# Pacing of the embedding-row gathers on the GpSimd queue from the second batch tile on

A Trainium2 kernel in raw Bass, reviewed for correctness before it was run.

## The reference

~~~python
import numpy as np
import jax
import jax.numpy as jnp
def _softmax(x, axis=-1):
    return jax.nn.softmax(x, axis=axis)
def _gelu(x):
    return jax.nn.gelu(x, approximate=True)
def _silu(x):
    return jax.nn.silu(x)
def _sigmoid(x):
    return jax.nn.sigmoid(x)
def _layernorm(x, axis=-1, eps=1e-05):
    m = jnp.mean(x, axis=axis, keepdims=True)
    v = jnp.var(x, axis=axis, keepdims=True)
    return (x - m) / jnp.sqrt(v + eps)
def _scatter_add(tgt, idx, src, axis=0):
    return tgt.at[idx].add(src)
def _segment_sum(src, seg, n):
    return jax.ops.segment_sum(src, seg, n)
kernel_name = 'mk_dlrm_tower_d1_rec_r8_303dd6'
def setup_inputs(seed: int=0):
    np.random.seed(seed)
    _w = jnp.asarray
    def _rec_inputs():
        import jax
        import jax.numpy as jnp
        _tk = jax.random.key(seed)
        dense_ctx = jax.random.normal(jax.random.fold_in(_tk, 190), (1024, 16), jnp.float32)
        ids = jnp.stack([jax.random.randint(jax.random.fold_in(_tk, 200 + f), (1024,), 0, v, jnp.int32) for f, v in enumerate([12500, 125000, 1000, 12500, 12500, 125000, 12500, 125000, 1000, 1000, 1000, 1000, 1250, 1000, 1250, 12500, 1250, 1000, 12500, 1250, 12500, 12500, 1250, 1000, 1250, 1250, 1000, 1000, 1000, 1000, 1000, 1000])], axis=1)
        tbl_0 = 0.05 * jax.random.normal(jax.random.fold_in(_tk, 500 + 0), (12500, 64), jnp.float32)
        tbl_1 = 0.05 * jax.random.normal(jax.random.fold_in(_tk, 500 + 1), (125000, 64), jnp.float32)
        tbl_2 = 0.05 * jax.random.normal(jax.random.fold_in(_tk, 500 + 2), (1000, 64), jnp.float32)
        tbl_3 = 0.05 * jax.random.normal(jax.random.fold_in(_tk, 500 + 3), (12500, 64), jnp.float32)
        tbl_4 = 0.05 * jax.random.normal(jax.random.fold_in(_tk, 500 + 4), (12500, 64), jnp.float32)
        tbl_5 = 0.05 * jax.random.normal(jax.random.fold_in(_tk, 500 + 5), (125000, 64), jnp.float32)
        tbl_6 = 0.05 * jax.random.normal(jax.random.fold_in(_tk, 500 + 6), (12500, 64), jnp.float32)
        tbl_7 = 0.05 * jax.random.normal(jax.random.fold_in(_tk, 500 + 7), (125000, 64), jnp.float32)
        tbl_8 = 0.05 * jax.random.normal(jax.random.fold_in(_tk, 500 + 8), (1000, 64), jnp.float32)
        tbl_9 = 0.05 * jax.random.normal(jax.random.fold_in(_tk, 500 + 9), (1000, 64), jnp.float32)
        tbl_10 = 0.05 * jax.random.normal(jax.random.fold_in(_tk, 500 + 10), (1000, 64), jnp.float32)
        tbl_11 = 0.05 * jax.random.normal(jax.random.fold_in(_tk, 500 + 11), (1000, 64), jnp.float32)
        tbl_12 = 0.05 * jax.random.normal(jax.random.fold_in(_tk, 500 + 12), (1250, 64), jnp.float32)
        tbl_13 = 0.05 * jax.random.normal(jax.random.fold_in(_tk, 500 + 13), (1000, 64), jnp.float32)
        tbl_14 = 0.05 * jax.random.normal(jax.random.fold_in(_tk, 500 + 14), (1250, 64), jnp.float32)
        tbl_15 = 0.05 * jax.random.normal(jax.random.fold_in(_tk, 500 + 15), (12500, 64), jnp.float32)
        tbl_16 = 0.05 * jax.random.normal(jax.random.fold_in(_tk, 500 + 16), (1250, 64), jnp.float32)
        tbl_17 = 0.05 * jax.random.normal(jax.random.fold_in(_tk, 500 + 17), (1000, 64), jnp.float32)
        tbl_18 = 0.05 * jax.random.normal(jax.random.fold_in(_tk, 500 + 18), (12500, 64), jnp.float32)
        tbl_19 = 0.05 * jax.random.normal(jax.random.fold_in(_tk, 500 + 19), (1250, 64), jnp.float32)
        tbl_20 = 0.05 * jax.random.normal(jax.random.fold_in(_tk, 500 + 20), (12500, 64), jnp.float32)
        tbl_21 = 0.05 * jax.random.normal(jax.random.fold_in(_tk, 500 + 21), (12500, 64), jnp.float32)
        tbl_22 = 0.05 * jax.random.normal(jax.random.fold_in(_tk, 500 + 22), (1250, 64), jnp.float32)
        tbl_23 = 0.05 * jax.random.normal(jax.random.fold_in(_tk, 500 + 23), (1000, 64), jnp.float32)
        tbl_24 = 0.05 * jax.random.normal(jax.random.fold_in(_tk, 500 + 24), (1250, 64), jnp.float32)
        tbl_25 = 0.05 * jax.random.normal(jax.random.fold_in(_tk, 500 + 25), (1250, 64), jnp.float32)
        tbl_26 = 0.05 * jax.random.normal(jax.random.fold_in(_tk, 500 + 26), (1000, 64), jnp.float32)
        tbl_27 = 0.05 * jax.random.normal(jax.random.fold_in(_tk, 500 + 27), (1000, 64), jnp.float32)
        tbl_28 = 0.05 * jax.random.normal(jax.random.fold_in(_tk, 500 + 28), (1000, 64), jnp.float32)
        tbl_29 = 0.05 * jax.random.normal(jax.random.fold_in(_tk, 500 + 29), (1000, 64), jnp.float32)
        tbl_30 = 0.05 * jax.random.normal(jax.random.fold_in(_tk, 500 + 30), (1000, 64), jnp.float32)
        tbl_31 = 0.05 * jax.random.normal(jax.random.fold_in(_tk, 500 + 31), (1000, 64), jnp.float32)
        _rk = jax.random.fold_in(_tk, 7)
        W_top1 = 0.0441942 * jax.random.normal(jax.random.fold_in(_tk, 801), (512, 512), jnp.float32)
        W_top2 = 0.0441942 * jax.random.normal(jax.random.fold_in(_tk, 802), (512, 256), jnp.float32)
        W_top3 = 0.0625 * jax.random.normal(jax.random.fold_in(_tk, 803), (256, 1), jnp.float32)
        b_top1 = jnp.zeros((512,), jnp.float32)
        b_top2 = jnp.zeros((256,), jnp.float32)
        return (dense_ctx, ids, tbl_0, tbl_1, tbl_2, tbl_3, tbl_4, tbl_5, tbl_6, tbl_7, tbl_8, tbl_9, tbl_10, tbl_11, tbl_12, tbl_13, tbl_14, tbl_15, tbl_16, tbl_17, tbl_18, tbl_19, tbl_20, tbl_21, tbl_22, tbl_23, tbl_24, tbl_25, tbl_26, tbl_27, tbl_28, tbl_29, tbl_30, tbl_31, W_top1, b_top1, W_top2, b_top2, W_top3)
    dense_ctx, ids, tbl_0, tbl_1, tbl_2, tbl_3, tbl_4, tbl_5, tbl_6, tbl_7, tbl_8, tbl_9, tbl_10, tbl_11, tbl_12, tbl_13, tbl_14, tbl_15, tbl_16, tbl_17, tbl_18, tbl_19, tbl_20, tbl_21, tbl_22, tbl_23, tbl_24, tbl_25, tbl_26, tbl_27, tbl_28, tbl_29, tbl_30, tbl_31, W_top1, b_top1, W_top2, b_top2, W_top3 = _rec_inputs()
    def _L0_rec_setup():
        import jax, jax.numpy as jnp
        import numpy as np
        B = 256
        NUM_FIELDS = 32
        EMBED = 64
        P = NUM_FIELDS * (NUM_FIELDS - 1) // 2
        _ROW, _COL = np.triu_indices(NUM_FIELDS, k=1)
        ROW_IDX = jnp.asarray(_ROW, dtype=jnp.int32)
        COL_IDX = jnp.asarray(_COL, dtype=jnp.int32)
        key = jax.random.key(seed)
        k1, k2 = jax.random.split(key)
        emb_inputs = jax.random.normal(k1, (B, NUM_FIELDS, EMBED), dtype=jnp.float32)
        fan_in = P * EMBED
        fan_out = EMBED
        std = float(np.sqrt(2.0 / (fan_in + fan_out)))
        kernel = jax.random.normal(k2, (EMBED, P, EMBED), dtype=jnp.float32) * std
        return {'emb_inputs': emb_inputs, 'kernel': kernel}
    _L0_rec_all = _L0_rec_setup()
    _L0_rec_in = {k: v for k, v in _L0_rec_all.items() if k in ('kernel',)}
    del _L0_rec_all
    return {'dense_ctx': dense_ctx, 'ids': ids, 'tbl_0': tbl_0, 'tbl_1': tbl_1, 'tbl_2': tbl_2, 'tbl_3': tbl_3, 'tbl_4': tbl_4, 'tbl_5': tbl_5, 'tbl_6': tbl_6, 'tbl_7': tbl_7, 'tbl_8': tbl_8, 'tbl_9': tbl_9, 'tbl_10': tbl_10, 'tbl_11': tbl_11, 'tbl_12': tbl_12, 'tbl_13': tbl_13, 'tbl_14': tbl_14, 'tbl_15': tbl_15, 'tbl_16': tbl_16, 'tbl_17': tbl_17, 'tbl_18': tbl_18, 'tbl_19': tbl_19, 'tbl_20': tbl_20, 'tbl_21': tbl_21, 'tbl_22': tbl_22, 'tbl_23': tbl_23, 'tbl_24': tbl_24, 'tbl_25': tbl_25, 'tbl_26': tbl_26, 'tbl_27': tbl_27, 'tbl_28': tbl_28, 'tbl_29': tbl_29, 'tbl_30': tbl_30, 'tbl_31': tbl_31, 'W_top1': W_top1, 'b_top1': b_top1, 'W_top2': W_top2, 'b_top2': b_top2, 'W_top3': W_top3, 'L0_rec_kernel': _L0_rec_in['kernel']}
def reference(dense_ctx, ids, tbl_0, tbl_1, tbl_2, tbl_3, tbl_4, tbl_5, tbl_6, tbl_7, tbl_8, tbl_9, tbl_10, tbl_11, tbl_12, tbl_13, tbl_14, tbl_15, tbl_16, tbl_17, tbl_18, tbl_19, tbl_20, tbl_21, tbl_22, tbl_23, tbl_24, tbl_25, tbl_26, tbl_27, tbl_28, tbl_29, tbl_30, tbl_31, W_top1, b_top1, W_top2, b_top2, W_top3, L0_rec_kernel):
    import jax
    import jax.numpy as jnp
    def _L0_rec_ref(emb_inputs, kernel):
        import jax, jax.numpy as jnp
        import numpy as np
        B = 256
        NUM_FIELDS = 32
        EMBED = 64
        P = NUM_FIELDS * (NUM_FIELDS - 1) // 2
        _ROW, _COL = np.triu_indices(NUM_FIELDS, k=1)
        ROW_IDX = jnp.asarray(_ROW, dtype=jnp.int32)
        COL_IDX = jnp.asarray(_COL, dtype=jnp.int32)
        p = emb_inputs[:, ROW_IDX]
        q = emb_inputs[:, COL_IDX]
        return jnp.einsum('bne,hne,bnh->bn', p, kernel, q)
    e = jnp.stack([tbl_0[ids[:, 0]], tbl_1[ids[:, 1]], tbl_2[ids[:, 2]], tbl_3[ids[:, 3]], tbl_4[ids[:, 4]], tbl_5[ids[:, 5]], tbl_6[ids[:, 6]], tbl_7[ids[:, 7]], tbl_8[ids[:, 8]], tbl_9[ids[:, 9]], tbl_10[ids[:, 10]], tbl_11[ids[:, 11]], tbl_12[ids[:, 12]], tbl_13[ids[:, 13]], tbl_14[ids[:, 14]], tbl_15[ids[:, 15]], tbl_16[ids[:, 16]], tbl_17[ids[:, 17]], tbl_18[ids[:, 18]], tbl_19[ids[:, 19]], tbl_20[ids[:, 20]], tbl_21[ids[:, 21]], tbl_22[ids[:, 22]], tbl_23[ids[:, 23]], tbl_24[ids[:, 24]], tbl_25[ids[:, 25]], tbl_26[ids[:, 26]], tbl_27[ids[:, 27]], tbl_28[ids[:, 28]], tbl_29[ids[:, 29]], tbl_30[ids[:, 30]], tbl_31[ids[:, 31]]], axis=1)
    z = _L0_rec_ref(e, L0_rec_kernel)
    z = z.reshape(z.shape[0], -1)
    h = jnp.concatenate([z, dense_ctx], axis=1)
    h = jnp.maximum(h @ W_top1 + b_top1, 0.0)
    h = jnp.maximum(h @ W_top2 + b_top2, 0.0)
    y = h @ W_top3
    return y
_drawn_inputs = setup_inputs
def setup_inputs(seed=0):
    import zlib
    import numpy as np
    out = dict(_drawn_inputs(seed))
    spreads = {'b_top1': (0.0, 0.1), 'b_top2': (0.0, 0.1)}
    factors = {'tbl_0': 8.0,
     'tbl_1': 8.0,
     'tbl_2': 8.0,
     'tbl_3': 8.0,
     'tbl_4': 8.0,
     'tbl_5': 8.0,
     'tbl_6': 8.0,
     'tbl_7': 8.0,
     'tbl_8': 8.0,
     'tbl_9': 8.0,
     'tbl_10': 8.0,
     'tbl_11': 8.0,
     'tbl_12': 8.0,
     'tbl_13': 8.0,
     'tbl_14': 8.0,
     'tbl_15': 8.0,
     'tbl_16': 8.0,
     'tbl_17': 8.0,
     'tbl_18': 8.0,
     'tbl_19': 8.0,
     'tbl_20': 8.0,
     'tbl_21': 8.0,
     'tbl_22': 8.0,
     'tbl_23': 8.0,
     'tbl_24': 8.0,
     'tbl_25': 8.0,
     'tbl_26': 8.0,
     'tbl_27': 8.0,
     'tbl_28': 8.0,
     'tbl_29': 8.0,
     'tbl_30': 8.0,
     'tbl_31': 8.0,
     'L0_rec_kernel': 8.0}
    for name, (base, spread) in spreads.items():
        noise = np.random.default_rng([zlib.crc32(name.encode()), seed]).standard_normal(out[name].shape)
        drawn = base * np.exp(spread * noise) if base else spread * noise
        out[name] = jnp.asarray(drawn.astype(out[name].dtype))
    for name, factor in factors.items():
        out[name] = (out[name] * factor).astype(out[name].dtype)
    return out
~~~

## The kernel before

This version passed the check below.

~~~python
from contextlib import ExitStack
from dataclasses import dataclass
import numpy as np
import concourse.bass as bass
from concourse import mybir
F32 = mybir.dt.float32
I32 = mybir.dt.int32
ALU = mybir.AluOpType
ACT = mybir.ActivationFunctionType
AX_X = mybir.AxisListType.X
P = 128
FIELDS = 32
EMBED = 64
BATCH = 1024
DENSE = 16
HID1, HID2 = 512, 256
TILES = BATCH // P
PAIRS = FIELDS * (FIELDS - 1) // 2
HALVES = 2
SLOTS = 8
BANK = SLOTS * EMBED
GROUPS = 4
GROUP = FIELDS // GROUPS
GROUP_PAIRS = GROUP // 2
@dataclass(frozen=True)
class Work:
    lower: tuple
    upper: tuple
    products: tuple
    slots: int = SLOTS
    def pieces(self):
        both = [(0, *p) for p in self.lower], [(1, *p) for p in self.upper]
        return [p for k in range(2) for side in both for p in side[k:k + 1]]
def full(m, c):
    return Work(((m, 0, SLOTS),), ((m, 0, SLOTS),), ((0, SLOTS, SLOTS * c, SLOTS * c),))
def own_first(g):
    m, f = GROUP_PAIRS * g, GROUP * g
    return Work(((m + 1, 0, 3), (m + 2, 3, 4)), ((m + 1, 0, 2), (m + 2, 2, 5)),
                ((0, 2, f, f), (2, 1, f + 3, f + 4), (3, 4, f, f)), 7)
def own_last(g):
    m, f = GROUP_PAIRS * g, GROUP * g
    return Work(((m, 0, 1), (m + 3, 1, 6)), ((m + 3, 0, 7),), ((0, 1, f + 1, f + 6), (1, 6, f, f)), 7)
def plan_blocks():
    def fulls(m):
        return [full(m, c) for c in range(m // GROUP_PAIRS)]
    blocks = [
        own_first(0), own_last(0), *fulls(4), *fulls(5), *fulls(6), own_first(1), *fulls(7), own_last(1),
        *fulls(8), *fulls(9), *fulls(10), own_first(2), *fulls(11), own_last(2),
        *fulls(12), *fulls(13), *fulls(14), own_first(3), *fulls(15)[:2], own_last(3), *fulls(15)[2:]]
    order = "SSTTTSSSTSTTTSST" "TSTTSTSSSTTSSTST"
    plan = list(zip(blocks, [kind == "T" for kind in order], strict=True))
    assert all(len(b.products) == 1 for b, turned in plan if turned)
    return plan
PLAN = plan_blocks()
BLOCKS = [b for b, _ in PLAN]
TURNED = [t for _, t in PLAN]
NB = len(BLOCKS)
NT = sum(TURNED)
NS = NB - NT
K_AT = [EMBED * sum(b.slots for b in BLOCKS[:n]) for n in range(NB + 1)]
T_INDEX = [sum(TURNED[:n]) for n in range(NB)]
S_INDEX = [n - T_INDEX[n] for n in range(NB)]
STRAIGHT_AT = [n for n in range(NB) if not TURNED[n]]
TURNED_AT = [n for n in range(NB) if TURNED[n]]
FIRST_PARTS = [(0, 4), (4, 6), (6, 8), (8, 10), (10, 12), (12, 14), (14, 16)]
SECOND_PARTS = [(0, 4), (4, 8), (8, 12), (12, 16)]
PARTS = [(0, 8), (8, 12), (12, 16)]
def parts_of(t):
    return (FIRST_PARTS, SECOND_PARTS)[t] if t < 2 else PARTS
def part_of(parts, n):
    return next(p for p, (_, stop) in enumerate(parts) if max(piece[0] for piece in BLOCKS[n].lower) < stop)
LOW = SLOTS // 2
ON_DVE = 4
USLOTS = 3
SRING = 8
H0S = 3
YS = 2
TRING = 13
EMBS = 2
GATHER_AT = [
    ("u", 9), ("u", 10), ("u", 12), ("mlp", 2), ("u", 13), ("u", 14), ("u", 15), ("u", 17), ("u", 18), ("mlp", 4),
    ("u", 19), ("u", 21), ("u", 22), ("pick", 0), ("pick", 3), ("u", 24), ("u", 26), ("pick", 4), ("pick", 7),
    ("u", 28), ("u", 29), ("u", 31), ("pick", 10)]
OWN_GATHER_AT = [
    ("u", 0), ("u", 1), ("u", 3), ("pick", 15), ("u", 4), ("u", 5), ("u", 6), ("u", 8), ("mlp", 0)]
FIRST_GATHERS = {10: ("turn", 0), 12: ("u", 0), 14: ("u", 1), 16: ("turn", 1), 18: ("u", 2), 20: ("u", 3),
                 21: ("turn", 2), 22: ("u", 4), 23: ("u", 5), 24: ("u", 6), 25: ("turn", 3), 26: ("u", 7),
                 27: ("u", 8), 28: ("u", 9), 29: ("turn", 4), 30: ("u", 10), 31: ("u", 11)}
SECOND_GATHERS = [
    ("u", 12), ("u", 13), ("u", 14), ("u", 15), ("turn", 5), ("u", 16), ("u", 17), ("u", 18), ("u", 19), ("u", 20),
    ("turn", 6), ("u", 21), ("u", 22), ("u", 24), ("u", 25), ("pick", 1), ("u", 26), ("u", 27), ("pick", 5),
    ("u", 28), ("u", 29), ("u", 30), ("u", 31)]
assert len(GATHER_AT) + len(OWN_GATHER_AT) == FIELDS and len(SECOND_GATHERS) == len(GATHER_AT)
def gather_step(t, f):
    early = f < len(GATHER_AT)
    tile, step = (t - 1, GATHER_AT[f]) if early else (t, OWN_GATHER_AT[f - len(GATHER_AT)])
    return tile, step
def places(n):
    b = BLOCKS[n]
    found = []
    for half, side in enumerate((b.lower, b.upper)):
        with_k = {at + d: 2 * m + half for m, at, w in side for d in range(w)}
        other = {p[0] + d: p[2 + half] + d for p in b.products for d in range(p[1])}
        found += [(half * SLOTS + s, with_k[s], other[s]) for s in range(b.slots)]
    return found
def act_slots(n):
    return [s for s, _, _ in places(n)][:HALVES * BLOCKS[n].slots - ON_DVE]
ACT_COLUMN = [sum(len(act_slots(k)) for k in range(n) if not TURNED[k]) for n in range(NB)]
ON_ACT = sum(len(act_slots(n)) for n in range(NB) if not TURNED[n])
STRAIGHT = ON_ACT + NS * ON_DVE
S_CHUNKS = (STRAIGHT + DENSE) // P
T_CHUNKS = NT * HALVES * SLOTS // P
DIRECT_FROM = 3
PHASES_AT = {7: 0, 9: 1, 10: 2, 12: 3, 17: 4, 19: 5}
RELU_AT = {0: (10, 0), 1: (17, 0)}
PHASES = len(PHASES_AT)
DIRECT_TO = RELU_AT[1][0] + (RELU_AT[1][1] > 0)
FIRST_DIRECT = ACT_COLUMN[DIRECT_FROM]
STOP_DIRECT = ACT_COLUMN[DIRECT_TO]
LAST_STRAIGHT = max(n for n in range(NB) if not TURNED[n])
LAST_ON_ACT = BLOCKS[LAST_STRAIGHT].slots
LAST_SHARED = ACT_COLUMN[LAST_STRAIGHT] + LAST_ON_ACT
CHUNKS = S_CHUNKS + T_CHUNKS
QUAD = 32
PICK = T_CHUNKS * P
assert (STRAIGHT + DENSE) % P == 0 and (NT * HALVES * SLOTS) % P == 0 and CHUNKS == 4
def sum_place(b, half, d):
    return d % T_CHUNKS, QUAD * (half * HALVES + d // T_CHUNKS), b
def pair_row(i, j):
    i, j = min(i, j), max(i, j)
    return i * (2 * FIELDS - i - 1) // 2 + j - i - 1
def w1_rows():
    rows = [None] * (T_CHUNKS * P)
    for n in range(NB):
        if TURNED[n]:
            for s, j, i in places(n):
                chunk, quad, place = sum_place(T_INDEX[n], s // SLOTS, s % SLOTS // 2)
                rows[chunk * P + quad + 2 * place + s % 2] = pair_row(i, j)
    straight = [n for n in range(NB) if not TURNED[n]]
    rows += [pair_row(i, j) for n in straight for s, i, j in places(n) if s in act_slots(n)]
    rows += [pair_row(i, j) for n in straight for s, i, j in places(n) if s not in act_slots(n)]
    return rows + list(range(PAIRS, PAIRS + DENSE))
K_PER_LOAD = 2
K_WITH_PART = [4, 6, 8, 10, 12, 14, 16]
FIRST_TURN_AT = {0: 0, 2: 1, 4: 2, 7: 3, 10: 4, 16: 5, 21: 6}
EARLY_TURN_AT = 27
FIRST_EARLY_TURN_AT = 28
SECOND_TURN_AT = {0: 1, 5: 2, 12: 3}
TURN_AT = {4: 1, 12: 2}
def own_turns(t):
    return SECOND_TURN_AT if t == 1 else TURN_AT
def early_turn(t, n):
    return t + 1 < TILES and n == (EARLY_TURN_AT if t else FIRST_EARLY_TURN_AT)
def slot_uses():
    uses = []
    for t in range(TILES):
        for n in range(NB):
            if t == 0 and n in FIRST_TURN_AT:
                uses.append(("turn", 0, FIRST_TURN_AT[n]))
            uses.append(("u", t, n))
            if t > 0 and n in own_turns(t):
                uses.append(("turn", t, own_turns(t)[n]))
            if early_turn(t, n):
                uses.append(("turn", t + 1, 0))
    return uses
SLOT_USE = {use: at for at, use in enumerate(slot_uses())}
def used(t, n):
    return SLOT_USE["u", t, n] + 1
def turned(t, n):
    return SLOT_USE["turn", t, part_of(parts_of(t), n)] + 1
assert all(turned(t, n) < used(t, n) for t in range(TILES) for n in range(NB))
PORTION = NT // 4
LATE_SPREAD_AT, SUMS_AT, LATE_SUMS_AT, SPREAD_AT = 4, 23, 27, 31
SPREAD_COPY_AT, LOGIT_COPY_AT = (4, 9), (21, 6)
LAST_SPREAD_AT = 29
PICKS_AT = [SUMS_AT, LATE_SUMS_AT, SPREAD_AT, LATE_SPREAD_AT]
STEPS = 3
LOGIT = CHUNKS - 1
def build(nc, ids, tables, k_pairs, dense, w1, b1, w2, b2, w3, ident, pick, out):
    with ExitStack() as ctx:
        def sb(name, shape, dt=F32):
            return ctx.enter_context(nc.sbuf_tensor(name, shape, dt))
        def sem(name):
            return ctx.enter_context(nc.semaphore(name))
        k_sb = sb("k_sb", [P, K_AT[NB]])
        emb = [sb(f"emb{u}", [P, FIELDS * EMBED]) for u in range(EMBS)]
        emb_t = [sb(f"emb_t{u}", [P, FIELDS // 2, P]) for u in range(2)]
        prod_s = sb("prod_s", [P, SRING * HALVES * BANK])
        prod_t = [sb(f"prod_t{s}", [P, HALVES * BANK]) for s in range(TRING)]
        h0 = [sb(f"h0_{t}", [P, STRAIGHT + DENSE]) for t in range(H0S)]
        h0_t = sb("h0_t", [P, CHUNKS, P])
        h1_t = sb("h1_t", [P, 4, P])
        h2_t = sb("h2_t", [P, 2, P])
        y_row = sb("y_row", [1, YS * P])
        w1_sb = sb("w1_sb", [P, 4, HID1])
        w2_sb = sb("w2_sb", [P, 4, HID2])
        w3_sb = sb("w3_sb", [P, 2])
        b1_sb = sb("b1_sb", [P, 4])
        b2_sb = sb("b2_sb", [P, 2])
        id_sb = sb("id_sb", [P, P])
        pick_sb = sb("pick_sb", [P, 62])
        ids_sb = sb("ids_sb", [P, TILES, FIELDS], I32)
        u_ps = [ctx.enter_context(nc.psum_tensor(f"u_ps{s}", [P, HALVES * BANK], F32)) for s in range(USLOTS)]
        side_ps = ctx.enter_context(nc.psum_tensor("side_ps", [P, 4, P], F32))
        acc_ps = ctx.enter_context(nc.psum_tensor("acc_ps", [P, 4, P], F32))
        mlp_ps = [side_ps[:, :2], acc_ps[:, 2:]]
        first_ids_loaded = sem("first_ids_loaded")
        ids_loaded = sem("ids_loaded")
        id_loaded = sem("id_loaded")
        pick_loaded = sem("pick_loaded")
        weights_loaded = sem("weights_loaded")
        dense_loaded = [sem(f"dense_loaded{b}") for b in range(H0S)]
        first_gathered = [sem(f"first_gathered{p}") for p in range(len(FIRST_PARTS))]
        second_gathered = [sem(f"second_gathered{p}") for p in range(len(SECOND_PARTS))]
        gathered = [[sem(f"gathered{b}_{p}") for p in range(len(PARTS))] for b in range(EMBS)]
        k_loaded = [sem(f"k_loaded{c}") for c in range(K_WITH_PART[-1])]
        slot_filled = sem("slot_filled")
        slot_emptied = sem("slot_emptied")
        summed_v = sem("summed_v")
        summed_a = sem("summed_a")
        acc_copied = sem("acc_copied")
        picked = sem("picked")
        side_spread = sem("side_spread")
        mlp_part = sem("mlp_part")
        acc_emptied = sem("acc_emptied")
        logit_mm = sem("logit_mm")
        side_copied = sem("side_copied")
        last_turned = sem("last_turned")
        last_copied = sem("last_copied")
        last_h1_mm = sem("last_h1_mm")
        last_h1_a = sem("last_h1_a")
        last_h1_v = sem("last_h1_v")
        last_h2_mm = sem("last_h2_mm")
        last_h2_a = sem("last_h2_a")
        last_h2_v = sem("last_h2_v")
        y_copied = sem("y_copied")
        stored = [sem(f"stored{b}") for b in range(YS)]
        last = TILES - 1
        h1_ps = [u_ps[SLOT_USE["u", last, n] % USLOTS][:, half * BANK:half * BANK + P]
                 for n in (NB - 3, NB - 2) for half in range(2)]
        h2_ps = [u_ps[SLOT_USE["u", last, NB - 1] % USLOTS][:, half * BANK:half * BANK + P] for half in range(2)]
        spread_ps = acc_ps[:, 4 - S_CHUNKS:]
        acc = acc_ps[:].rearrange("p c b -> p (c b)")
        def buffer(t, n):
            at = (t * NS + S_INDEX[n]) % SRING
            return prod_s[:, at * HALVES * BANK:(at + 1) * HALVES * BANK]
        block = ctx.enter_context(nc.Block())
        @block.gpsimd
        def _(pool):
            pool.wait_ge(first_ids_loaded, 16)
            for t in range(TILES):
                if t == 1:
                    pool.wait_ge(ids_loaded, 16)
                for f in range(FIELDS):
                    part = next(p for p, (_, stop) in enumerate(parts_of(t)) if f < 2 * stop)
                    arrived = (first_gathered, second_gathered)[t][part] if t < 2 else gathered[t % EMBS][part]
                    if t == 0 and f in FIRST_GATHERS or t == 1 and f < len(SECOND_GATHERS):
                        kind, at = SECOND_GATHERS[f] if t else FIRST_GATHERS[f]
                        if kind == "pick":
                            pool.wait_ge(picked, at + 1)
                        else:
                            pool.wait_ge(slot_emptied, SLOT_USE[kind, 0, at] + 1)
                    elif t > 0:
                        tile, (kind, at) = gather_step(t, f)
                        if kind == "u":
                            pool.wait_ge(slot_filled, used(tile, at))
                        elif kind == "pick":
                            of = tile - 1 if at >= 3 * PORTION else tile
                            pool.wait_ge(picked, of * NT + at + 1)
                        else:
                            pool.wait_ge(mlp_part, (tile - 1) * PHASES + at + 1)
                    nc.gpsimd.indirect_dma_start(
                        emb[t % EMBS][:, f * EMBED:(f + 1) * EMBED], None, tables[f],
                        bass.IndirectOffsetOnAxis(ap=ids_sb[:, t, f:f + 1], axis=0),
                    ).then_inc(arrived, 16)
        @block.sync
        def _(sp):
            by_tile = ids.rearrange("(t p) f -> p t f", p=P)
            sp.dma_start(ids_sb[:, 0], by_tile[:, 0]).then_inc(first_ids_loaded, 16)
            sp.dma_start(id_sb[:], ident).then_inc(id_loaded, 16)
            sp.dma_start(ids_sb[:, 1:], by_tile[:, 1:]).then_inc(ids_loaded, 16)
            c = 0
            for p, stop in enumerate(K_WITH_PART):
                while c < stop:
                    if c == 1 or (c > 1 and c == K_WITH_PART[p - 1]):
                        first, last = FIRST_PARTS[p]
                        sp.wait_ge(first_gathered[p], 16 * 2 * (last - first))
                    cols = slice(K_AT[c * K_PER_LOAD], K_AT[min((c + 1) * K_PER_LOAD, NB)])
                    sp.dma_start(k_sb[:, cols], k_pairs[:, cols]).then_inc(k_loaded[c], 16)
                    c += 1
            sp.dma_start(pick_sb[:], pick).then_inc(pick_loaded, 16)
            def load_dense(t):
                sp.dma_start(h0[t % H0S][:, STRAIGHT:], dense[bass.ts(t, P), :]).then_inc(dense_loaded[t % H0S], 16)
            for t in range(H0S):
                load_dense(t)
            sp.dma_start(w1_sb[:], w1.rearrange("(c p) n -> p c n", p=P)).then_inc(weights_loaded, 16)
            sp.dma_start(w2_sb[:], w2.rearrange("(c p) n -> p c n", p=P)).then_inc(weights_loaded, 16)
            sp.dma_start(w3_sb[:], w3).then_inc(weights_loaded, 16)
            sp.dma_start(b1_sb[:], b1).then_inc(weights_loaded, 16)
            sp.dma_start(b2_sb[:], b2).then_inc(weights_loaded, 16)
            for t in range(TILES):
                sp.wait_ge(y_copied, t + 1)
                sp.dma_start(out[:, bass.ts(t, P)], y_row[:, bass.ts(t % YS, P)]).then_inc(stored[t % YS], 16)
                if t + H0S < TILES:
                    load_dense(t + H0S)
            for b in range(YS):
                sp.wait_ge(stored[b], 16 * (TILES // YS))
        @block.scalar
        def _(act):
            def sum_block(t, n, first, stop):
                act.wait_ge(slot_emptied, used(t, n))
                product = buffer(t, n)
                here = act_slots(n)[:LAST_ON_ACT] if (t, n) == (last, LAST_STRAIGHT) else act_slots(n)
                for at in range(first, min(stop, len(here))):
                    slot = product[:, here[at] * EMBED:(here[at] + 1) * EMBED]
                    column = ACT_COLUMN[n] + at
                    to = h0[t % H0S] if DIRECT_FROM <= n < DIRECT_TO else acc
                    done = nc.scalar.activation(slot, slot, ACT.Copy, accum_out=to[:, column:column + 1])
                    if at == len(here) - 1:
                        done.then_inc(summed_a, 1)
            def empty_acc(t):
                act.wait_ge(summed_a, t * NS + S_INDEX[DIRECT_FROM])
                nc.scalar.activation(h0[t % H0S][:, :FIRST_DIRECT], acc[:, :FIRST_DIRECT], ACT.Copy).then_inc(acc_emptied, 1)
            def copy_acc(t):
                act.wait_ge(summed_a, (t + 1) * NS)
                stop = ON_ACT if t < last else LAST_SHARED
                nc.scalar.activation(h0[t % H0S][:, STOP_DIRECT:stop], acc[:, STOP_DIRECT:stop], ACT.Copy).then_inc(acc_copied, 1)
            def copy_spread(t):
                act.wait_ge(side_spread, t + 1)
                nc.scalar.activation(h0_t[:], side_ps[:], ACT.Copy).then_inc(side_copied, 1)
            def hidden1(t):
                act.wait_ge(mlp_part, PHASES * t + 4)
                for m in range(4):
                    done = nc.scalar.activation(h1_t[:, m], mlp_ps[m // 2][:, m % 2], ACT.Relu, bias=b1_sb[:, m:m + 1])
                done.then_inc(side_copied, 1)
            def hidden2(t):
                act.wait_ge(mlp_part, PHASES * t + 6)
                for m in range(2):
                    done = nc.scalar.activation(h2_t[:, m], mlp_ps[m][:, 0], ACT.Relu, bias=b2_sb[:, m:m + 1])
                done.then_inc(side_copied, 1)
            def copy_logit(t):
                act.wait_ge(logit_mm, t + 1)
                if t + 1 < TILES:
                    act.wait_ge(picked, (t + 1) * NT + PORTION)
                if t >= YS:
                    act.wait_ge(stored[t % YS], 16 * (t // YS))
                nc.scalar.activation(y_row[:, bass.ts(t % YS, P)], side_ps[0:1, LOGIT], ACT.Copy).then_inc(y_copied, 1)
            for t in range(TILES):
                if t == 1:
                    act.wait_ge(weights_loaded, 80)
                for n in range(NB):
                    if n == DIRECT_FROM:
                        empty_acc(t)
                    begun = 0
                    for step, (at, sums) in ((copy_logit, LOGIT_COPY_AT), (copy_spread, SPREAD_COPY_AT),
                                             (hidden1, RELU_AT[0]), (hidden2, RELU_AT[1])):
                        if t > 0 and at == n:
                            if not TURNED[n] and sums > begun:
                                sum_block(t, n, begun, sums)
                                begun = sums
                            step(t - 1)
                    if not TURNED[n]:
                        sum_block(t, n, begun, HALVES * SLOTS)
                    if t > 0 and n == 0:
                        copy_acc(t - 1)
            copy_acc(last)
            act.wait_ge(picked, TILES * NT)
            nc.scalar.activation(h0_t[:, :T_CHUNKS], side_ps[:, :T_CHUNKS], ACT.Copy).then_inc(last_copied, 1)
            act.wait_ge(last_turned, 1)
            nc.scalar.activation(h0_t[:, T_CHUNKS:], spread_ps, ACT.Copy).then_inc(last_copied, 1)
            for m in (0, 2):
                act.wait_ge(last_h1_mm, m + 1)
                nc.scalar.activation(h1_t[:, m], h1_ps[m], ACT.Relu, bias=b1_sb[:, m:m + 1]).then_inc(last_h1_a, 1)
            act.wait_ge(last_h2_mm, 1)
            nc.scalar.activation(h2_t[:, 0], h2_ps[0], ACT.Relu, bias=b2_sb[:, 0:1]).then_inc(last_h2_a, 1)
            copy_logit(last)
        @block.vector
        def _(dve):
            def copy_turned(t, part):
                at = SLOT_USE["turn", t, part]
                dve.wait_ge(slot_filled, at + 1)
                first, last = parts_of(t)[part]
                turned_half = u_ps[at % USLOTS][:].rearrange("p (h m b) -> p m h b", h=HALVES, b=P // 2)
                nc.vector.tensor_copy(emb_t[t % 2][:, first:last, :].rearrange("p m (h b) -> p m h b", h=HALVES),
                                      turned_half[:, :last - first]).then_inc(slot_emptied, 1)
            def multiply(t, n):
                at = SLOT_USE["u", t, n]
                dve.wait_ge(slot_filled, at + 1)
                u = u_ps[at % USLOTS][:].rearrange("p (h x) -> p h x", h=HALVES)
                if TURNED[n]:
                    at = t * NT + T_INDEX[n]
                    (_, _, i0, _), = BLOCKS[n].products
                    low = emb_t[t % 2][:, i0 // 2:i0 // 2 + LOW, :].rearrange("p k b -> p (k b)")
                    done = nc.vector.tensor_tensor(
                        prod_t[at % TRING][:].rearrange("p (h x) -> p h x", h=HALVES), u,
                        low.unsqueeze(1).to_broadcast([P, HALVES, BANK]), ALU.mult)
                else:
                    at = t * NS + S_INDEX[n]
                    if at >= SRING:
                        dve.wait_ge(summed_a, at - SRING + 1)
                    product = buffer(t, n).rearrange("p (h x) -> p h x", h=HALVES)
                    by_field = emb[t % EMBS][:].rearrange("p (f e) -> p f e", e=EMBED)
                    for s, w, lower, upper in BLOCKS[n].products:
                        cols = slice(s * EMBED, (s + w) * EMBED)
                        if lower == upper:
                            low = emb[t % EMBS][:, lower * EMBED:(lower + w) * EMBED]
                            low = low.unsqueeze(1).to_broadcast([P, HALVES, w * EMBED])
                        else:
                            low = by_field[:, lower:upper + 1:upper - lower]
                        done = nc.vector.tensor_tensor(product[:, :, cols], u[:, :, cols], low, ALU.mult)
                done.then_inc(slot_emptied, 1)
            def sum_two(t, k):
                first, second = STRAIGHT_AT[k], STRAIGHT_AT[k + 1]
                dve.wait_ge(slot_emptied, used(t, second))
                if (t, second) == (last, LAST_STRAIGHT):
                    upper = buffer(t, second)[:, BANK:BANK + (ON_ACT - LAST_SHARED) * EMBED]
                    nc.vector.tensor_reduce(h0[t % H0S][:, LAST_SHARED:ON_ACT],
                                            upper.rearrange("p (n e) -> p n e", e=EMBED), AX_X, ALU.add)
                step = HALVES * BANK + (BLOCKS[second].slots - BLOCKS[first].slots) * EMBED
                start = (t * NS + k) % SRING * HALVES * BANK + (SLOTS + BLOCKS[first].slots - ON_DVE) * EMBED
                column = ON_ACT + k * ON_DVE
                nc.vector.tensor_reduce(h0[t % H0S][:, column:column + 2 * ON_DVE].rearrange("p (k n) -> p k n", k=2),
                                        two_runs(start, step), AX_X, ALU.add).then_inc(summed_v, 1)
            def two_runs(start, step):
                both = prod_s[:, start:start + 2 * step] if start + 2 * step <= SRING * HALVES * BANK else None
                if both is None:
                    both = prod_s[:, start + ON_DVE * EMBED - step:start + ON_DVE * EMBED + step]
                    return both.rearrange("p (k x) -> p k x", k=2)[:, :, step - ON_DVE * EMBED:].rearrange(
                        "p k (n e) -> p k n e", e=EMBED)
                return both.rearrange("p (k x) -> p k x", k=2)[:, :, :ON_DVE * EMBED].rearrange(
                    "p k (n e) -> p k n e", e=EMBED)
            for t in range(TILES):
                for n in range(NB):
                    if t == 0 and n in FIRST_TURN_AT:
                        copy_turned(0, FIRST_TURN_AT[n])
                    multiply(t, n)
                    if t > 0 and n in own_turns(t):
                        copy_turned(t, own_turns(t)[n])
                    if early_turn(t, n):
                        copy_turned(t + 1, 0)
                    if n > 0 and not TURNED[n - 1] and S_INDEX[n - 1] % 2 == 1:
                        sum_two(t, S_INDEX[n - 1] - 1)
                if not TURNED[NB - 1]:
                    sum_two(t, NS - 2)
            dve.wait_ge(weights_loaded, 80)
            for m in (1, 3):
                dve.wait_ge(last_h1_mm, m + 1)
                nc.vector.tensor_scalar(h1_t[:, m], h1_ps[m], b1_sb[:, m:m + 1], 0.0, ALU.add, ALU.max,
                                        ).then_inc(last_h1_v, 1)
            dve.wait_ge(last_h2_mm, 2)
            nc.vector.tensor_scalar(h2_t[:, 1], h2_ps[1], b2_sb[:, 1:2], 0.0, ALU.add, ALU.max).then_inc(last_h2_v, 1)
        @block.tensor
        def _(pe):
            def slot_free(at):
                if at >= USLOTS:
                    pe.wait_ge(slot_emptied, at - USLOTS + 1)
                return u_ps[at % USLOTS]
            def turn_part(t, part):
                first, stop = parts_of(t)[part]
                if t < 2:
                    pe.wait_ge((first_gathered, second_gathered)[t][part], 16 * 2 * (stop - first))
                else:
                    pe.wait_ge(gathered[t % EMBS][part], 16 * 2 * (stop - first) * (t // EMBS))
                u = slot_free(SLOT_USE["turn", t, part])
                for m in range(first, stop):
                    for half in range(HALVES):
                        rows = slice(half * P // 2, (half + 1) * P // 2)
                        at = half * BANK + (m - first) * P // 2
                        done = nc.tensor.transpose(u[:, at:at + P // 2],
                                                   emb[t % EMBS][rows, 2 * m * EMBED:(2 * m + 2) * EMBED],
                                                   id_sb[rows, rows])
                done.then_inc(slot_filled, 1)
            def block_u(t, n):
                at = SLOT_USE["u", t, n]
                if turned(t, n) > at - USLOTS + 1:
                    pe.wait_ge(slot_emptied, turned(t, n))
                u = slot_free(at)
                if t == 0:
                    pe.wait_ge(k_loaded[n // K_PER_LOAD], 16)
                if TURNED[n]:
                    (m, _, _), = BLOCKS[n].lower
                    for d in range(LOW):
                        for half in range(HALVES):
                            rows = slice(half * EMBED, (half + 1) * EMBED)
                            done = nc.tensor.matmul(
                                u[:, half * BANK + d * P:half * BANK + (d + 1) * P],
                                k_sb[rows, K_AT[n] + d * P:K_AT[n] + (d + 1) * P],
                                emb_t[t % 2][rows, m], start=True, stop=True)
                else:
                    for half, m, s, w in BLOCKS[n].pieces():
                        rows = slice(half * EMBED, (half + 1) * EMBED)
                        done = nc.tensor.matmul(
                            u[:, half * BANK + s * EMBED:half * BANK + (s + w) * EMBED], emb_t[t % 2][rows, m],
                            k_sb[rows, K_AT[n] + s * EMBED:K_AT[n] + (s + w) * EMBED], start=True, stop=True)
                done.then_inc(slot_filled, 1)
            def pick_sums(t, first, stop):
                for b in range(first, stop):
                    at = t * NT + b
                    pe.wait_ge(slot_emptied, used(t, TURNED_AT[b]))
                    for half in range(HALVES):
                        for d in range(0, LOW, T_CHUNKS):
                            _, quad, place = sum_place(b, half, d)
                            cols = slice(half * BANK + d * P, half * BANK + d * P + PICK)
                            done = nc.tensor.matmul(
                                side_ps[quad:quad + QUAD, :T_CHUNKS].rearrange("p c b -> p (c b)"),
                                pick_sb[:, 30 - 2 * place:62 - 2 * place], prod_t[at % TRING][:, cols],
                                start=(b == 0), stop=(b == NT - 1))
                    done.then_inc(picked, 1)
            def sums(t):
                if t > 0:
                    logit(t - 1)
                pick_sums(t, 0, PORTION)
            def late_sums(t):
                if t > 0:
                    pe.wait_ge(y_copied, t)
                pick_sums(t, PORTION, 2 * PORTION)
            def late_spread(t):
                pick_sums(t, 3 * PORTION, NT)
                spread_straight(t, side_ps[:, T_CHUNKS:]).then_inc(side_spread, 1)
            def spread_straight(t, to):
                pe.wait_ge(dense_loaded[t % H0S], 16 * (t // H0S + 1))
                pe.wait_ge(summed_v, (t + 1) * NS // 2)
                pe.wait_ge(acc_copied, t + 1)
                for c in range(S_CHUNKS):
                    done = nc.tensor.transpose(to[:, c], h0[t % H0S][:, c * P:(c + 1) * P], id_sb[:])
                return done
            def layer(to, weights, x, swapped, m0, m1):
                for c in range(4):
                    for half, m in enumerate((m1, m0) if swapped else (m0, m1)):
                        rows = slice(half * P // 2, (half + 1) * P // 2)
                        done = nc.tensor.matmul(to[m], weights[rows, c, m * P:(m + 1) * P], x[rows, c],
                                                start=(not swapped and c == 0), stop=(swapped and c == 3))
                done.then_inc(mlp_part, 1)
            def hidden(t, phase):
                if phase == 0:
                    pe.wait_ge(side_copied, STEPS * t + 1)
                    pe.wait_ge(acc_emptied, t + 2)
                elif phase == 4:
                    pe.wait_ge(side_copied, STEPS * t + 2)
                else:
                    pe.wait_ge(mlp_part, PHASES * t + phase)
                pair, swapped = phase // 2, phase % 2 == 1
                if pair < 2:
                    layer([mlp_ps[m // 2][:, m % 2] for m in range(4)], w1_sb, h0_t, swapped, pair, pair + 2)
                else:
                    layer([mlp_ps[m][:, 0] for m in range(2)], w2_sb, h1_t, swapped, 0, 1)
            def logit(t):
                pe.wait_ge(side_copied, STEPS * t + 3)
                logit_sums().then_inc(logit_mm, 1)
            def logit_sums():
                for c in range(2):
                    done = nc.tensor.matmul(side_ps[0:1, LOGIT], w3_sb[:, c:c + 1], h2_t[:, c],
                                            start=(c == 0), stop=(c == 1))
                return done
            def last_hidden1(m, first, stop):
                for c in range(first, stop):
                    done = nc.tensor.matmul(h1_ps[m], w1_sb[:, c, m * P:(m + 1) * P], h0_t[:, c],
                                            start=(c == 0), stop=(c == CHUNKS - 1))
                return done
            def last_hidden2():
                pe.wait_ge(slot_emptied, used(last, NB - 1))
                for c in range(4):
                    if c % 2 == 0:
                        pe.wait_ge(last_h1_a, c // 2 + 1)
                    else:
                        pe.wait_ge(last_h1_v, c // 2 + 1)
                    for m in range(2):
                        done = nc.tensor.matmul(h2_ps[m], w2_sb[:, c, m * P:(m + 1) * P], h1_t[:, c],
                                                start=(c == 0), stop=(c == 3))
                        if c == 3:
                            done.then_inc(last_h2_mm, 1)
            pe.wait_ge(id_loaded, 16)
            for t in range(TILES):
                if t == 1:
                    pe.wait_ge(weights_loaded, 80)
                for n in range(NB):
                    if t == 0 and n in FIRST_TURN_AT:
                        turn_part(0, FIRST_TURN_AT[n])
                    block_u(t, n)
                    if t > 0:
                        if n == LATE_SPREAD_AT:
                            late_spread(t - 1)
                        if n in own_turns(t):
                            turn_part(t, own_turns(t)[n])
                        if n in PHASES_AT:
                            hidden(t - 1, PHASES_AT[n])
                    if n == SUMS_AT:
                        if t == 0:
                            pe.wait_ge(pick_loaded, 16)
                        sums(t)
                    if n == LATE_SUMS_AT:
                        late_sums(t)
                    if early_turn(t, n):
                        turn_part(t + 1, 0)
                    if n == (SPREAD_AT if t + 1 < TILES else LAST_SPREAD_AT):
                        pick_sums(t, 2 * PORTION, 3 * PORTION)
            pick_sums(last, 3 * PORTION, NT - 1)
            pick_sums(last, NT - 1, NT)
            spread_straight(last, spread_ps).then_inc(last_turned, 1)
            pe.wait_ge(slot_emptied, used(last, NB - 2))
            pe.wait_ge(last_copied, 1)
            for m in range(4):
                last_hidden1(m, 0, T_CHUNKS)
            pe.wait_ge(last_copied, 2)
            for m in range(4):
                last_hidden1(m, T_CHUNKS, CHUNKS).then_inc(last_h1_mm, 1)
            last_hidden2()
            pe.wait_ge(last_h2_a, 1)
            pe.wait_ge(last_h2_v, 1)
            logit_sums().then_inc(logit_mm, 1)
def by_partition(v):
    return np.ascontiguousarray(np.asarray(v).reshape(-1, P).T)
def k_by_block(k):
    blocks = np.empty((HALVES * EMBED, K_AT[NB]), k.dtype)
    for n in range(NB):
        for s, with_k, other in places(n):
            pair = k[:, pair_row(with_k, other)]
            half, at = s // SLOTS, K_AT[n] + s % SLOTS * EMBED
            blocks[half * EMBED:(half + 1) * EMBED, at:at + EMBED] = pair if with_k > other else pair.T
    return blocks
def kernel(**inputs):
    import concourse.bacc as bacc
    from concourse.bass_utils import run_bass_kernel_spmd
    pick = np.zeros((P, 62), np.float32)
    pick[:EMBED, 30] = 1
    pick[EMBED:, 31] = 1
    arrays = {
        "ids": np.asarray(inputs["ids"]),
        "k_pairs": np.ascontiguousarray(k_by_block(np.asarray(inputs["L0_rec_kernel"]))),
        "dense": np.asarray(inputs["dense_ctx"]),
        "w1": np.asarray(inputs["W_top1"])[w1_rows()],
        "b1": by_partition(inputs["b_top1"]),
        "w2": np.asarray(inputs["W_top2"]),
        "b2": by_partition(inputs["b_top2"]),
        "w3": by_partition(inputs["W_top3"]),
        "ident": np.eye(P, dtype=np.float32),
        "pick": pick,
    }
    for f in range(FIELDS):
        arrays[f"tbl_{f}"] = np.asarray(inputs[f"tbl_{f}"])
    nc = bacc.Bacc("TRN2", target_bir_lowering=False, num_devices=1)
    ap = {n: nc.dram_tensor(n, a.shape, mybir.dt.from_np(a.dtype), kind="ExternalInput").ap()
          for n, a in arrays.items()}
    out = nc.dram_tensor("out", (1, BATCH), F32, kind="ExternalOutput").ap()
    build(nc, ap["ids"], [ap[f"tbl_{f}"] for f in range(FIELDS)], ap["k_pairs"], ap["dense"],
          ap["w1"], ap["b1"], ap["w2"], ap["b2"], ap["w3"], ap["ident"], ap["pick"], out)
    r = run_bass_kernel_spmd(nc, [arrays], core_ids=[0])
    return r.results[0]["out"].reshape(BATCH, 1)
~~~

## The change

The kernel prefetches the next batch tile's 32 embedding gathers while the current tile computes. Previously, from tile 2 on and for the last nine fields of tile 1, each gather waited for its own milestone on the tensor engine. From tile 2 on, the change replaces these milestones with one wait, on the vector engine having emptied block `THIRD_FROM` of the preceding tile. A small GpSimd memset into a private column of `pause` precedes each gather and spaces them out. Tile 1 keeps its `SECOND_GATHERS` schedule for 23 fields and issues the remaining nine without further waits.

~~~diff
--- before.py
+++ after.py
@@ -76,26 +76,16 @@
 H0S = 3
 YS = 2
 TRING = 13
 EMBS = 2
-GATHER_AT = [
-    ("u", 9), ("u", 10), ("u", 12), ("mlp", 2), ("u", 13), ("u", 14), ("u", 15), ("u", 17), ("u", 18), ("mlp", 4),
-    ("u", 19), ("u", 21), ("u", 22), ("pick", 0), ("pick", 3), ("u", 24), ("u", 26), ("pick", 4), ("pick", 7),
-    ("u", 28), ("u", 29), ("u", 31), ("pick", 10)]
-OWN_GATHER_AT = [
-    ("u", 0), ("u", 1), ("u", 3), ("pick", 15), ("u", 4), ("u", 5), ("u", 6), ("u", 8), ("mlp", 0)]
 FIRST_GATHERS = {10: ("turn", 0), 12: ("u", 0), 14: ("u", 1), 16: ("turn", 1), 18: ("u", 2), 20: ("u", 3),
                  21: ("turn", 2), 22: ("u", 4), 23: ("u", 5), 24: ("u", 6), 25: ("turn", 3), 26: ("u", 7),
                  27: ("u", 8), 28: ("u", 9), 29: ("turn", 4), 30: ("u", 10), 31: ("u", 11)}
 SECOND_GATHERS = [
     ("u", 12), ("u", 13), ("u", 14), ("u", 15), ("turn", 5), ("u", 16), ("u", 17), ("u", 18), ("u", 19), ("u", 20),
     ("turn", 6), ("u", 21), ("u", 22), ("u", 24), ("u", 25), ("pick", 1), ("u", 26), ("u", 27), ("pick", 5),
     ("u", 28), ("u", 29), ("u", 30), ("u", 31)]
-assert len(GATHER_AT) + len(OWN_GATHER_AT) == FIELDS and len(SECOND_GATHERS) == len(GATHER_AT)
-def gather_step(t, f):
-    early = f < len(GATHER_AT)
-    tile, step = (t - 1, GATHER_AT[f]) if early else (t, OWN_GATHER_AT[f - len(GATHER_AT)])
-    return tile, step
+THIRD_FROM = 9
 def places(n):
     b = BLOCKS[n]
     found = []
     for half, side in enumerate((b.lower, b.upper)):
@@ -199,8 +189,9 @@
         b2_sb = sb("b2_sb", [P, 2])
         id_sb = sb("id_sb", [P, P])
         pick_sb = sb("pick_sb", [P, 62])
         ids_sb = sb("ids_sb", [P, TILES, FIELDS], I32)
+        pause = sb("pause", [P, (TILES - 1) * FIELDS])
         u_ps = [ctx.enter_context(nc.psum_tensor(f"u_ps{s}", [P, HALVES * BANK], F32)) for s in range(USLOTS)]
         side_ps = ctx.enter_context(nc.psum_tensor("side_ps", [P, 4, P], F32))
         acc_ps = ctx.enter_context(nc.psum_tensor("acc_ps", [P, 4, P], F32))
         mlp_ps = [side_ps[:, :2], acc_ps[:, 2:]]
@@ -259,17 +250,12 @@
                         if kind == "pick":
                             pool.wait_ge(picked, at + 1)
                         else:
                             pool.wait_ge(slot_emptied, SLOT_USE[kind, 0, at] + 1)
-                    elif t > 0:
-                        tile, (kind, at) = gather_step(t, f)
-                        if kind == "u":
-                            pool.wait_ge(slot_filled, used(tile, at))
-                        elif kind == "pick":
-                            of = tile - 1 if at >= 3 * PORTION else tile
-                            pool.wait_ge(picked, of * NT + at + 1)
-                        else:
-                            pool.wait_ge(mlp_part, (tile - 1) * PHASES + at + 1)
+                    elif t > 1 and f == 0:
+                        pool.wait_ge(slot_emptied, used(t - 1, THIRD_FROM))
+                    if t > 0:
+                        nc.gpsimd.memset(pause[:, (t - 1) * FIELDS + f:(t - 1) * FIELDS + f + 1], 0.0)
                     nc.gpsimd.indirect_dma_start(
                         emb[t % EMBS][:, f * EMBED:(f + 1) * EMBED], None, tables[f],
                         bass.IndirectOffsetOnAxis(ap=ids_sb[:, t, f:f + 1], axis=0),
                     ).then_inc(arrived, 16)
~~~

## The check

The check is the build for the chip, then a run in the instruction-level simulator with its race detector on. The run must end, and the outputs must be finite and agree with the reference within bounds. The ways it can end:

A. it passes
B. a data race: two accesses to the same memory (SBUF, PSUM or DRAM) that nothing orders, a PSUM bank conflict among them
C. a semaphore race: a wait that different increments can meet, or an increment or clear that is not ordered with a wait and can change what the wait sees
D. deadlock or hang: instructions wait on each other for ever, whether the build finds the cycle, the simulator stops, or the run times out
E. NaN or inf turns up in an output or on the way
F. wrong values: finite, but they differ from the reference by more than the check allows
G. a read of memory that was never written or still holds another tile's data, or an access out of bounds
H. the build refuses the kernel: no space, an operand or instruction that the hardware rules do not allow, or a check of the builder such as low-precision accumulation
I. the chip stops the program with an error

## The review, before the run

**Reuse of `emb` (highest risk).** A gather for tile t writes `emb[t % EMBS]`, which tile t-2 used. Its readers are the PE transposes in `turn_part` and the straight products in `multiply` on DVE; ScalarE never touches `emb`. The new guard is `pool.wait_ge(slot_emptied, used(t - 1, THIRD_FROM))`.

Slot uses by number:
- Tile 0 has 32 blocks, 7 turns and 1 early turn, so 40 uses.
- Tile 1 has 32 + 3 + 1 = 36, ending at 76.
- Tiles 2 to 6 have 35 each.

For t=2, `used(1, 9)` is 40 + 9 blocks + 2 own turns + 1 = 52, past the 40 that close tile 0. For t=3, `used(2, 9)` is 76 + 9 + 1 + 1 = 87, past 76. Only DVE increments `slot_emptied`, and its program order matches `slot_uses()`. The count therefore proves that every multiply of tile t-2 finished.

The PE transposes are covered too. Their last one increments `slot_filled`, DVE waits for that in `copy_turned`, and only then increments `slot_emptied`. Fields 1 to 31 have no wait of their own but follow field 0 in Pool program order.

**Tile 1, fields 23 to 31.** These lost their waits. They write `emb[1]`, which nothing used earlier, so the old waits were pacing only. `ids_loaded` is still waited for at `t == 1`.

**Gather to reader.** PE waits for the full count. For `PARTS[0]`, 16 gathers give 256 per tile, against `16 * 2 * 8 * (t // EMBS)`: 256, 512, 768 for tiles 2, 4, 6, and likewise for tiles 3, 5, 7. DVE reaches the raw fields through `slot_filled`, after PE's wait on the part. None of this changed.

**Mixing of rounds on `gathered`.** Tile t+2's increments must not help satisfy tile t's wait. PE's last wait for tile t is at block 12 of tile t. Tile t+2's first gather needs DVE past block 9 of tile t+1, which is later. The same chain orders the two gathers' writes to one buffer.

**Deadlock.** Tile t's gathers need block 9 of tile t-1. Through block 9, that tile needs parts 0 and 1, or 0 to 2 for tile 1, and all its gathers are already ahead in the Pool queue. The early turn of tile t at block 27 of tile t-1 comes after the release point. No cycle exists.

**`pause`.** Its shape is `[P, 224]` and the index reaches 6*32 + 31 = 223. Each memset has its own column and nothing reads it, so consecutive Pool instructions carry no dependency. The Trainium skill's "GPSIMD Engine Reference" warns about cross-core read-after-write between Pool instructions, and there is no such read here.

**Space.** Per-partition bytes:

| Tensors | Bytes |
|---|---|
| `k_sb` | 63488 |
| `emb` | 16384 |
| `emb_t` | 16384 |
| `prod_s` | 32768 |
| `prod_t` | 53248 |
| `h0` | 3072 |
| `h0_t` to `y_row` | 6144 |
| weights and biases | 12320 |
| identity, pick, ids | 1784 |
| `pause` | 896 |

The total is 206488. The Trainium skill's "SBUF — State Buffer" page gives about 208 KiB usable, 212992, so it fits with about 6 KiB to spare.

**Burst size.** Up to 32 gathers may now queue together; the old code already issued ten at the start of tile 0 without a wait. Each gather has 128 row descriptors per side, so 4096 at 16 bytes is 64 KiB per side. The carveout of 16 KiB per partition over 16 partitions is 256 KiB per side.

**Names.** `GATHER_AT`, `OWN_GATHER_AT` and `gather_step` have no remaining users. `SECOND_GATHERS`, `used` and `PORTION` are still defined and used. The `if`/`elif` chain leaves the `t > 0` memset outside it, as intended.

**Numerics.** No arithmetic changed.

Least trust goes to the single wait that now guards all 32 writes into `emb`. The counts above close it.

Chances: A 95%, B 2%, C 0.5%, D 0.5%, E 0.25%, F 0.5%, G 0.25%, H 0.75%, I 0.25%.

Forecast: A

## The result

The version passed the check. It also gave the right result on a Trainium2 chip.

## An earlier try

An earlier version of this change failed with a data race:

~~~text
RaceCondition: Single-core race (core 0)
WRITE(pause) without proper synchronization with prior op WRITE(pause) which is Pool instruction #37, but this WRITE is only synchronized with Pool instructions through #4.
Prior Instruction I-168 :  PL Memset wait:S[slot_emptied]>=18 out=[dt.float32@pause_set:[[8, 128], [1, 8]]] mode=Const constant=0 
Current Instruction I-173 :  PL Memset wait:S[slot_emptied]>=19 out=[dt.float32@pause_set:[[8, 128], [1, 8]]] mode=Const constant=0 
~~~

From that version to this one:

~~~diff
--- before.py
+++ after.py
@@ -190,7 +190,7 @@
         id_sb = sb("id_sb", [P, P])
         pick_sb = sb("pick_sb", [P, 62])
         ids_sb = sb("ids_sb", [P, TILES, FIELDS], I32)
-        pause = sb("pause", [P, 8])
+        pause = sb("pause", [P, (TILES - 1) * FIELDS])
         u_ps = [ctx.enter_context(nc.psum_tensor(f"u_ps{s}", [P, HALVES * BANK], F32)) for s in range(USLOTS)]
         side_ps = ctx.enter_context(nc.psum_tensor("side_ps", [P, 4, P], F32))
         acc_ps = ctx.enter_context(nc.psum_tensor("acc_ps", [P, 4, P], F32))
@@ -254,7 +254,7 @@
                     elif t > 1 and f == 0:
                         pool.wait_ge(slot_emptied, used(t - 1, THIRD_FROM))
                     if t > 0:
-                        nc.gpsimd.memset(pause[:], 0.0)
+                        nc.gpsimd.memset(pause[:, (t - 1) * FIELDS + f:(t - 1) * FIELDS + f + 1], 0.0)
                     nc.gpsimd.indirect_dma_start(
                         emb[t % EMBS][:, f * EMBED:(f + 1) * EMBED], None, tables[f],
                         bass.IndirectOffsetOnAxis(ap=ids_sb[:, t, f:f + 1], axis=0),
~~~

## Which parts matter

Each of these was run through the same check:

- the change without its part at lines 80 to 85 (from `GATHER_AT = [`) of the kernel before: passed the check

## Why

**Write after write on `pause`.** This is the only place where a run above shows a failure. The earlier try declared `pause` as `[P, 8]`, and every trip of tiles 1 to 7 ran `nc.gpsimd.memset(pause[:], 0.0)`. The detector refused two of those memsets, printed with `wait:S[slot_emptied]>=18` and `>=19`.

Those waits can be counted out. `("u", 12)` of tile 0 follows 12 blocks and 5 turns, so its use number is 17 and its wait is 18. `("u", 13)` gives 19. They belong to fields 0 and 1 of tile 1, so the race appeared at the first chance.

Both writes are Pool instructions storing the same constant to the same bytes, in program order. The detector still asks for a semaphore: the later write was "only synchronized with Pool instructions through #4".

The present version adds no semaphore. It gives each memset the column `(t - 1) * FIELDS + f`. For t from 1 to 7 and f from 0 to 31 this runs from 0 to 223 with no repeat, inside `[P, (TILES - 1) * FIELDS]`. Nothing reads `pause`, so no pair is left to order. An index of `f` alone would repeat columns in the next tile; whether the waits in between would order those writes was not run.

**Reuse of `emb`.** Before field 0 of tile t, from t = 2, Pool runs `pool.wait_ge(slot_emptied, used(t - 1, THIRD_FROM))`. Tile 0 has 40 slot uses, and `used(1, 9)` is 40 + 9 + 2 + 1 = 52. Only DVE increments `slot_emptied`, and it does so in the order of `slot_uses()`. A count of 52 therefore means that every multiply of tile 0 is done. Each PE transpose of `emb` is done too, because `copy_turned` waits for it on `slot_filled` before it adds its increment.

Fields 1 to 31 have no wait of their own and rely on Pool program order behind field 0. Naming tile t-2 in that wait would give `used(1, 9)` for tile 3, which leaves the later straight blocks of tile 1 still reading `emb[1]` (not run).

**Tile 1, fields 23 to 31.** They lost their waits, but they write `emb[1]` for the first time, and `second_gathered` is used by tile 1 alone. The removed waits were pacing.

**Deadlock.** In PE code order, block 9 of tile t-1 comes before `turn_part(t, 0)`, which follows block 27. Pool waits for DVE to empty block 9. Of the gathers, that block needs only those of tile t-1 and earlier tiles, which stand earlier in the Pool queue.

A `THIRD_FROM` of 28 would close a cycle. PE would wait in `turn_part(t, 0)` for gathers that Pool holds back, while Pool would wait for block 28, which stands behind that turn (not run).

**The deleted tables.** The run that kept lines 80 to 85 (`GATHER_AT` and `OWN_GATHER_AT`) passed. In the changed code nothing reads those names, so that run only confirms that deleting them does not matter.

**Not settled.** No run removes the `emb` wait, the memsets or the waits separately. The value 9 rests on counting; any block of tile t-1 up to 27 gives the same ordering by the same argument. Nothing shows how much delay a memset adds.

## On a chip

The version gave the right result on a Trainium2 chip, but no timing is shown, so whether a one-column memset spaces the gathers as intended stays open. In the earlier try's message the `slot_emptied` wait is printed on the Memset itself, and the gather behind it then leans on Pool order; the Trainium skill's "GPSIMD Engine Reference" says the eight cores are not synchronised with each other between Pool instructions, though each starts the next one as it finishes its own share of the last. The right result agrees with that order holding but does not prove it for every timing.

## The review in hindsight

The forecast was right. Two steps decided it: "Each memset has its own column and nothing reads it, so consecutive Pool instructions carry no dependency", and the slot counts 52 against 40 and 87 against 76 for the reuse of `emb`. The earlier try confirms the first step, since the shared `[P, 8]` tile failed on exactly that dependency.

One small flaw remains. The supporting sentence speaks only of read-after-write ("there is no such read here"), while the hazard that the columns remove is write-after-write between two memsets. A reader who kept only that sentence could pass the shared tile, because nothing reads it either. The review gave its least trust to the `emb` wait; the one failure shown, in the earlier try, lay in the scratch tile.

## What to carry to other kernels

When an instruction is added only for its delay, check where it writes: the detector refused two Pool memsets to the same bytes although they stood in program order, stored the same constant and were never read. Giving each trip its own bytes removed the fault without a semaphore. When many per-transfer waits become one, count the semaphore value at the new wait against the last use of the buffer being overwritten, and check that the milestone the new wait names can be reached without anything that needs the transfers it holds back.
